# A change to a kernel

A Trainium2 kernel in raw Bass. Each change is traced through the code before it is run; then its result is given, and at the end why.

## The inputs

From the reference program:

~~~python
kernel_name = 'mk_adaln_attn_ffn_d1_seqx_r8_3993b3'
~~~

The reference program's inputs, by name, type and shape:

~~~text
x: float32 [8, 256, 128]
cond_512: float32 [8, 64]
L0_cond_weight: float32 [128, 128]
L0_cond_bias: float32 [128]
L0_cond_affine_w: float32 [128, 64]
L0_cond_affine_b: float32 [128]
L0_attn_Wq: float32 [128, 128]
L0_attn_bq: float32 [128]
L0_attn_Wk: float32 [128, 128]
L0_attn_bk: float32 [128]
L0_attn_Wv: float32 [128, 128]
L0_attn_bv: float32 [128]
L0_attn_Wo: float32 [128, 128]
L0_attn_bo: float32 [128]
L0_cond2_W_dec: float32 [64, 3870]
L0_cond2_b_dec: float32 [3870]
L0_cond2_V: float32 [30, 128]
L0_ffn_w1: float32 [512, 128]
L0_ffn_b1: float32 [512]
L0_ffn_w2: float32 [128, 512]
L0_ffn_b2: float32 [128]
~~~

## The kernel

This version passes the check below.

~~~python
from contextlib import ExitStack
import concourse.bass as bass
from concourse import mybir
ALU = mybir.AluOpType
ACT = mybir.ActivationFunctionType
AX = mybir.AxisListType
F32 = mybir.dt.float32
BF16 = mybir.dt.bfloat16
P = 128
B = 8
L = 256
T = L // P
C = 128
H = 16
D = C // H
W = 64
K = 30
F = 512
NF = F // P
SLOTS = 3
STACK = 6 * D
MROW = STACK
KST = 65
UC = K // 2 * (C + 1)
MASK0 = 65
V_BIAS, V_AFFB, V_BQ, V_BK, V_BV, V_BO, V_B2, V_B1 = 0, 1, 2, 3, 4, 5, 6, 7
NV = V_B1 + NF
def build(nc, xT, condaff, wvecs, wqkvT, rope, rowsb, wdec, mats, vdec, w12, w12n, zeros2, outT):
    with ExitStack() as ctx:
        def sb(name, shape, dt=F32):
            return ctx.enter_context(nc.sbuf_tensor(name, shape, dt))
        def sem(name):
            return ctx.enter_context(nc.semaphore(name))
        X = sb("X", [P, B * L])
        CONDAFF = sb("CONDAFF", [2 * W, 2 * B + C])
        COND, AFF = CONDAFF[0:W, 0:B], CONDAFF[0:W, 2 * B:]
        COND2 = CONDAFF[:, 0:2 * B]
        WVEC = sb("WVEC", [P, NV + C])
        VEC, WM = WVEC[:, 0:NV], WVEC[:, NV:]
        WQKV = sb("WQKV", [P, 3 * C])
        ROPE = sb("ROPE", [P, 2, L])
        ROWSB = sb("ROWSB", [P, 3, P], BF16)
        ROWSQ, ROWSK, IDB = (ROWSB[:, i, :] for i in range(3))
        MATS = sb("MATS", [P, 2 * C])
        VDEC = sb("VDEC", [K, C + B * (C + 1)])
        ID, WO = MATS[:, 0:C], MATS[:, C:]
        VMAT, BDEC = VDEC[:, 0:C], VDEC[:, C:].rearrange("k (b i) -> k b i", b=B)
        W12 = sb("W12", [P, 2, F])
        STY = sb("STY", [P, B])
        STY2 = sb("STY2", [P, B])
        WM2 = sb("WM2", [P, C])
        DEM = sb("DEM", [P, 2, B])
        DCO = sb("DCO", [P, B])
        UDEC = sb("UDEC", [2 * B, UC])
        UT = sb("UT", [K, B, C + 1])
        WB = sb("WB", [P, B, C])
        BB = sb("BB", [P, B])
        SG = sb("SG", [P, 2, F])
        ALPHA = sb("ALPHA", [P, NF + 1])
        XM = sb("XM", [P, 2, L])
        Y1 = sb("Y1", [P, L])
        Y = sb("Y", [P, 2, L])
        QK = sb("QK", [P, 2, L])
        RC = sb("RC", [P, 2, L])
        RS = sb("RS", [P, 2, L])
        RP = sb("RP", [P, 2, 2, L])
        PARTS = sb("PARTS", [P, 2, 3, L], BF16)
        REST = sb("REST", [P, 2, L])
        QS = [sb(f"QS{i}", [P, H, L], BF16) for i in range(SLOTS)]
        KS = [sb(f"KS{i}", [P, H, L], BF16) for i in range(SLOTS)]
        VA = [sb(f"VA{i}", [P, T, H, 32]) for i in range(4)]
        MX = sb("MX", [P, 2, T, H])
        MP = sb("MP", [P, 2, T, 2, 8], BF16)
        NM = sb("NM", [P, 2, L], BF16)
        PX = sb("PX", [P, 12, 1024])
        WDEC = PX[:, 8:10, :].rearrange("p a c -> p (a c)")[:, 0:UC]
        W12N = PX[:, 10, :].rearrange("p (s f) -> p s f", s=2)
        ABS = PX[:, 11, 0:F]
        HS = PX[:, 0:4, :].rearrange("p (s m) (n t) -> p s (m n) t", s=2, n=2)
        O2 = PX[:, 4, :].rearrange("p (s t) -> p s t", s=2)
        OUT = PX[:, 5, :].rearrange("p (s t) -> p s t", s=2)
        OT = sb("OT", [P, 4, L])
        RL = sb("RL", [P, T, H])
        ON = sb("ON", [P, T, C])
        AT = sb("AT", [P, L])
        X1 = sb("X1", [P, B * L])
        FT = sb("FT", [P, 2, 2 * L])
        SCR = [nc.dram_tensor(f"parts{i}", [2, 3, P, L], BF16, kind="Internal").ap() for i in range(2)]
        SCRU = nc.dram_tensor("decoded", [2 * B, UC], F32, kind="Internal").ap()
        PST = [ctx.enter_context(nc.psum_tensor(f"PST{i}", [P, 512], F32)) for i in range(3)]
        PSM = [ctx.enter_context(nc.psum_tensor(f"PSM{i}", [P, 512], F32)) for i in range(3)]
        POUT = ctx.enter_context(nc.psum_tensor("POUT", [P, 512], F32))
        PIN = ctx.enter_context(nc.psum_tensor("PIN", [P, 512], F32))
        PH = [PST[0], PST[1], PST[2], PSM[0]]
        PF = [PSM[1], PSM[2]]
        PWB = [PSM[0], PSM[1], PSM[2]]
        PDEC = [PST[0], PST[1], PST[2], POUT]
        in_first = sem("in_first")
        in_x0 = sem("in_x0")
        in_x = sem("in_x")
        in_qkv = sem("in_qkv")
        in_rope = sem("in_rope")
        in_rows = sem("in_rows")
        in_dec = sem("in_dec")
        in_mats = sem("in_mats")
        in_vdec = sem("in_vdec")
        in_ffn = sem("in_ffn")
        prep = sem("prep")
        prep_psum = sem("prep_psum")
        prep_act = sem("prep_act")
        rows_set = sem("rows_set")
        va_set = sem("va_set")
        xm_ready = sem("xm_ready")
        y_psum = sem("y_psum")
        y1_ready = sem("y1_ready")
        y_ready = sem("y_ready")
        qk_psum = sem("qk_psum")
        qk_sb = sem("qk_sb")
        v_psum = sem("v_psum")
        v_ready = sem("v_ready")
        rope_terms = sem("rope_terms")
        rope_cos = sem("rope_cos")
        rope_ready = sem("rope_ready")
        part1_made = sem("part1_made")
        part_made = sem("part_made")
        scratch = [sem(f"scratch{i}") for i in range(2)]
        stack = [sem(f"stack{i}") for i in range(SLOTS)]
        m_rows = [[sem(f"m_rows{i}{j}") for j in range(2)] for i in range(SLOTS)]
        smax_psum = sem("smax_psum")
        smax_read = sem("smax_read")
        m_hi = sem("m_hi")
        m_parts = sem("m_parts")
        m_psum = sem("m_psum")
        m_sb = sem("m_sb")
        st_psum = sem("st_psum")
        exp_done = sem("exp_done")
        mask_done = sem("mask_done")
        o_psum = sem("o_psum")
        o_sb = sem("o_sb")
        tr_psum = sem("tr_psum")
        rl_ready = sem("rl_ready")
        norm_done = sem("norm_done")
        at_psum = sem("at_psum")
        at_sb = sem("at_sb")
        wo_psum = sem("wo_psum")
        x1_ready = sem("x1_ready")
        dec_psum = sem("dec_psum")
        dec_sb = sem("dec_sb")
        dec_scratch = sem("dec_scratch")
        dec_turned = sem("dec_turned")
        wb_psum = sem("wb_psum")
        ut_ready = sem("ut_ready")
        wb_ready = sem("wb_ready")
        alpha_ready = sem("alpha_ready")
        sign_ready = sem("sign_ready")
        o2_psum = sem("o2_psum")
        o2_sb = sem("o2_sb")
        h_psum = sem("h_psum")
        h_sb = sem("h_sb")
        f_psum = sem("f_psum")
        f_scaled = sem("f_scaled")
        out_ready = sem("out_ready")
        out_stored = [sem(f"out_stored{i}") for i in range(2)]
        def wait(eng, s, n):
            if n > 0:
                eng.wait_ge(s, n)
        N_DEC = -(-UC // 512)
        N_WB = 3
        STACKED = 6
        def stack_value(b):
            n = 0
            for bb in range(b % SLOTS, b + 1, SLOTS):
                n += 16 * (STACKED + (bb >= SLOTS))
            return n
        def unit_of(n):
            half, u = divmod(n, 6)
            return (half, 8 * half + 4 * u, 4, 0) if u < 2 else (half, 8 * half + 2 * (u - 2), 2, 1)
        block = ctx.enter_context(nc.Block())
        @block.sync
        def _(sp):
            sp.dma_start(CONDAFF[:, :], condaff).then_inc(in_first, 16)
            sp.dma_start(WVEC[:, :], wvecs).then_inc(in_first, 16)
            sp.dma_start(X[:, 0:2 * L], xT[:, 0:2 * L]).then_inc(in_x0, 16)
            sp.dma_start(WQKV[:, :], wqkvT).then_inc(in_qkv, 16)
            sp.dma_start(ROWSB[:, :, :], rowsb).then_inc(in_rows, 16)
            sp.dma_start(ROPE[:, :, :], rope).then_inc(in_rope, 16)
            sp.dma_start(WDEC[:, :], wdec).then_inc(in_dec, 16)
            sp.dma_start(X[:, 2 * L:], xT[:, 2 * L:]).then_inc(in_x, 16)
            sp.dma_start(MATS[:, :], mats).then_inc(in_mats, 16)
            sp.dma_start(VDEC[:, :], vdec).then_inc(in_vdec, 16)
            sp.dma_start(W12[:, :, :], w12).then_inc(in_ffn, 16)
            sp.dma_start(W12N[:, :, :], w12n).then_inc(in_ffn, 16)
            def store_parts(b):
                sp.wait_ge(part_made, 3 * (b + 1))
                if b >= 2:
                    sp.wait_ge(stack[(b - 2) % SLOTS], stack_value(b - 2))
                sp.dma_start(SCR[b % 2].rearrange("s n p t -> p (s n) t"),
                             PARTS[:, :, :, :].rearrange("p s n t -> p (s n) t")) \
                    .then_inc(scratch[b % 2], 16)
            def stack_rows(b):
                s = b % SLOTS
                sp.wait_ge(scratch[b % 2], 16 * (b // 2 + 1))
                sp.wait_ge(rows_set, min(2 * (s + 1), 2 * SLOTS))
                if b >= SLOTS:
                    sp.wait_ge(st_psum, 12 * (b - SLOTS + 1))
                    sp.dma_start(QS[s][MROW:MROW + 2, :, :], zeros2).then_inc(stack[s], 16)
                q = SCR[b % 2][0].rearrange("n (d h) t -> (n d) (h t)", d=D)
                k = SCR[b % 2][1].rearrange("n (d h) t -> (n d) (h t)", d=D)
                sp.dma_start(QS[s][0:24, :, :].rearrange("p h t -> p (h t)"), q[0:24]).then_inc(stack[s], 16)
                sp.dma_start(QS[s][24:40, :, :].rearrange("p h t -> p (h t)"), q[0:16]).then_inc(stack[s], 16)
                sp.dma_start(QS[s][40:48, :, :].rearrange("p h t -> p (h t)"), q[0:8]).then_inc(stack[s], 16)
                sp.dma_start(KS[s][0:24, :, :].rearrange("p h t -> p (h t)"),
                             k[0:8].unsqueeze(0).to_broadcast([3, 8, H * L])).then_inc(stack[s], 16)
                sp.dma_start(KS[s][24:40, :, :].rearrange("p h t -> p (h t)"),
                             k[8:16].unsqueeze(0).to_broadcast([2, 8, H * L])).then_inc(stack[s], 16)
                sp.dma_start(KS[s][40:48, :, :].rearrange("p h t -> p (h t)"), k[16:24]).then_inc(stack[s], 16)
            def place_max(b, half):
                s = b % SLOTS
                sp.wait_ge(m_sb, 2 * b + half + 1)
                for part in range(2):
                    sp.dma_start(QS[s][MROW + part:MROW + part + 1, 8 * half:8 * half + 8, :],
                                 NM[8 * part:8 * part + 8, half, :]).then_inc(m_rows[s][half], 16)
            def turn_decoded():
                sp.wait_ge(dec_sb, N_DEC)
                sp.dma_start(SCRU, UDEC[:, :]).then_inc(dec_scratch, 16)
                sp.wait_ge(dec_scratch, 16)
                for a in range(2):
                    sp.dma_start(UT[K // 2 * a:K // 2 * (a + 1), :, :],
                                 SCRU[B * a:B * (a + 1)].rearrange("b (k i) -> k b i", k=K // 2)) \
                        .then_inc(dec_turned, 16)
            for s in range(-3, B + 1):
                if 0 <= s < B:
                    place_max(s, 1)
                if 0 <= s + 2 < B:
                    stack_rows(s + 2)
                if 0 <= s + 1 < B:
                    place_max(s + 1, 0)
                if 0 <= s + 3 < B:
                    store_parts(s + 3)
                if s == 0:
                    turn_decoded()
            for p in range(B // 2):
                sp.wait_ge(out_ready, p + 1)
                sp.dma_start(outT[:, 2 * L * p:2 * L * (p + 1)], OUT[:, p % 2, :]).then_inc(out_stored[p % 2], 16)
            for o in out_stored:
                sp.wait_ge(o, 16 * (B // 4))
        @block.tensor
        def _(pe):
            mm = pe.matmul
            pe.wait_ge(in_first, 32)
            mm(PIN[:, 0:B], AFF[:, :], COND[:, :], start=True, stop=True).then_inc(prep_psum, 1)
            pe.wait_ge(prep, 3)
            mm(PIN[:, B:2 * B], WM2[:, :], STY2[:, :], start=True, stop=True).then_inc(prep_psum, 1)
            def y_product(b):
                pe.wait_ge(xm_ready, b + 1)
                if b == 0:
                    pe.wait_ge(prep, 4)
                else:
                    pe.wait_ge(v_ready, b)
                    wait(pe, m_sb, 2 * (b - 3) + 2)
                mm(PIN[:, 0:L], WM[:, :], XM[:, b % 2, :], start=True, stop=True).then_inc(y_psum, 1)
            def qk_product(b):
                if b == 0:
                    pe.wait_ge(in_qkv, 16)
                pe.wait_ge(y_ready, b + 1)
                mm(PIN[:, 0:L], WQKV[:, 0:C], Y[:, b % 2, :], start=True, stop=True)
                mm(PIN[:, L:2 * L], WQKV[:, C:2 * C], Y[:, b % 2, :], start=True, stop=True) \
                    .then_inc(qk_psum, 1)
            def v_product(b):
                pe.wait_ge(qk_sb, 2 * (b + 1))
                if b >= SLOTS:
                    pe.wait_ge(m_sb, 2 * (b - 2) + 1)
                for t in range(T):
                    m = mm(PIN[:, t * P:(t + 1) * P], Y[:, b % 2, t * P:(t + 1) * P], WQKV[:, 2 * C:],
                           start=True, stop=True)
                m.then_inc(v_psum, 1)
            def scores_for_max(b, n):
                s = b % SLOTS
                _, h0, nh, t = unit_of(n)
                if n == 0:
                    pe.wait_ge(stack[s], stack_value(b))
                wait(pe, smax_read, 12 * b + n - 2)
                out = PSM[(12 * b + n) % 3]
                for i in range(nh):
                    h = h0 + i
                    q = slice(t * P, (t + 1) * P)
                    at = i * (t + 1) * P
                    if t:
                        mm(out[:, at:at + P], QS[s][0:KST, h, q], KS[s][0:KST, h, 0:P], start=True, stop=True)
                        at += P
                    m = mm(out[:, at:at + P], QS[s][:, h, q], KS[s][:, h, q], start=True, stop=True)
                m.then_inc(smax_psum, 1)
            def turn_max(b, half):
                pe.wait_ge(m_parts, 2 * b + half + 1)
                wait(pe, m_sb, 2 * b + half)
                if b == 0 and half == 0:
                    pe.wait_ge(in_rows, 16)
                    pe.wait_ge(v_ready, SLOTS)
                elif half == 0:
                    pe.wait_ge(qk_sb, 2 * min(b + 3, B))
                else:
                    pe.wait_ge(v_ready, min(b + 3, B))
                for t in range(T):
                    m = pe.transpose(PIN[0:16, 384 + 64 * t:448 + 64 * t].bitcast(BF16),
                                     MP[:, half, t, :, :].rearrange("p a h -> p (a h)"),
                                     IDB[:, :])
                m.then_inc(m_psum, 1)
            def scores(b, u):
                s = b % SLOTS
                half, w = divmod(u, 6)
                if w == 0:
                    pe.wait_ge(m_rows[s][half], 32 * (b // SLOTS + 1))
                if b == 0 and u == 0:
                    pe.wait_ge(dec_sb, N_DEC)
                wait(pe, exp_done, 12 * b + u - 2)
                out = PST[(12 * b + u) % 3]
                if w < 4:
                    for i in range(2):
                        h = 8 * half + 2 * w + i
                        m = mm(out[:, i * L:(i + 1) * L], KS[s][0:KST, h, 0:P], QS[s][0:KST, h, :],
                               start=True, stop=True)
                else:
                    for i in range(4):
                        h = 8 * half + 4 * (w - 4) + i
                        m = mm(out[:, i * P:(i + 1) * P], KS[s][0:KST, h, P:L], QS[s][0:KST, h, P:L],
                               start=True, stop=True)
                m.then_inc(st_psum, 1)
            def pv(b, half):
                if half == 0:
                    wait(pe, x1_ready, b)
                    pe.wait_ge(v_ready, b + 1)
                else:
                    pe.wait_ge(o_sb, 2 * b + 1)
                pe.wait_ge(mask_done, 6 * b + 3 * half + 3)
                px = 6 * (b % 2) + 3 * half
                for g in range(2):
                    for j in range(4):
                        h = 8 * half + 4 * g + j
                        mm(POUT[32 * j:32 * j + 32, g * L:(g + 1) * L], VA[b % 4][:, 0, h, :],
                           PX[:, px + g, j * L:(j + 1) * L], start=True, stop=False, skip_group_check=True)
                    for j in range(4):
                        h = 8 * half + 4 * g + j
                        m = mm(POUT[32 * j:32 * j + 32, g * L + P:(g + 1) * L], VA[b % 4][:, 1, h, :],
                               PX[:, px + 2, (4 * g + j) * P:(4 * g + j + 1) * P], start=False, stop=True,
                               skip_group_check=True)
                m.then_inc(o_psum, 1)
            def turn_out(b, t):
                pe.wait_ge(o_sb, 2 * b + 2)
                if t:
                    pe.wait_ge(norm_done, 2 * b + 1)
                for g in range(4):
                    m = pe.transpose(POUT[:, g * P:(g + 1) * P], OT[:, g, t * P:(t + 1) * P], ID[:, :])
                m.then_inc(tr_psum, 1)
            def turn_heads(b):
                pe.wait_ge(norm_done, 2 * b + 2)
                for t in range(T):
                    m = pe.transpose(POUT[:, t * P:(t + 1) * P], ON[:, t, :], ID[:, :])
                m.then_inc(at_psum, 1)
            def out_product(b):
                pe.wait_ge(at_sb, b + 1)
                mm(POUT[:, L:2 * L], WO[:, :], AT[:, :], start=True, stop=True).then_inc(wo_psum, 1)
            def decode(n):
                if n == 0:
                    pe.wait_ge(in_dec, 16)
                cols = slice(512 * n, min(512 * (n + 1), UC))
                mm(PDEC[n][0:2 * B, 0:cols.stop - cols.start], COND2, WDEC[:, cols], start=True, stop=True) \
                    .then_inc(dec_psum, 1)
            def decode_weights():
                pe.wait_ge(in_vdec, 16)
                pe.wait_ge(ut_ready, 1)
                pe.wait_ge(smax_read, 12 * B)
                for b in range(B):
                    mm(PWB[b // 4][:, b % 4 * P:(b % 4 + 1) * P], UT[:, b, 0:C], VMAT, start=True, stop=True)
                mm(PWB[2][:, 0:B], VMAT, UT[:, :, C], start=True, stop=True).then_inc(wb_psum, 1)
            for s in range(-3, 0):
                y_product(s + 3)
                if s > -3:
                    decode(2 * s + 4)
                qk_product(s + 3)
                if s > -3:
                    decode(2 * s + 5)
                v_product(s + 3)
            for tick in range(12):
                scores_for_max(0, tick)
                if tick == 8:
                    turn_max(0, 0)
            for s in range(B):
                if s == B - 1:
                    decode_weights()
                front, big, now, tail = (0 <= x < B for x in (s + 3, s + 1, s, s - 1))
                for tick in range(12):
                    if tick == 1 and now:
                        turn_max(s, 1)
                    if big:
                        scores_for_max(s + 1, tick)
                    if now:
                        scores(s, tick)
                    if tick == 2 and front:
                        y_product(s + 3)
                    if tick == 2 and tail:
                        pv(s - 1, 1)
                    if tick == 4 and front:
                        qk_product(s + 3)
                    if tick == 4 and tail:
                        turn_out(s - 1, 0)
                    if tick == 6 and tail:
                        turn_out(s - 1, 1)
                    if tick == 7 and big:
                        turn_max(s + 1, 0)
                    if tick == 8 and front:
                        v_product(s + 3)
                    if tick == 8 and tail:
                        turn_heads(s - 1)
                    if tick == 10 and tail:
                        out_product(s - 1)
                    if tick == 11 and now:
                        pv(s, 0)
            def o2_product(p):
                if p == 0:
                    pe.wait_ge(wb_ready, N_WB)
                    pe.wait_ge(m_sb, 2 * B)
                else:
                    pe.wait_ge(o2_sb, 2 * p)
                pe.wait_ge(x1_ready, 2 * p + 2)
                for i in range(2):
                    b = 2 * p + i
                    m = mm(PIN[:, i * L:(i + 1) * L], WB[:, b, :], X1[:, b * L:(b + 1) * L],
                           start=True, stop=True)
                m.then_inc(o2_psum, 1)
            def h_products(p):
                if p == 0:
                    pe.wait_ge(sign_ready, 1)
                    pe.wait_ge(exp_done, 12 * B)
                    pe.wait_ge(wb_ready, N_WB)
                pe.wait_ge(o2_sb, 2 * p + 2)
                for n in range(NF):
                    wait(pe, h_sb, NF * (p - 1) + n + 1 if p else 0)
                    mm(PH[n][:, :], SG[:, 0, n * P:(n + 1) * P], O2[:, p % 2, :], start=True, stop=True) \
                        .then_inc(h_psum, 1)
            def f_products(p):
                wait(pe, f_scaled, p - 1)
                for n in range(NF):
                    pe.wait_ge(h_sb, NF * p + n + 1)
                    m = mm(PF[p % 2][:, :], SG[:, 1, n * P:(n + 1) * P], HS[:, p % 2, n, :], start=(n == 0),
                           stop=(n == NF - 1))
                m.then_inc(f_psum, 1)
            o2_product(0)
            pv(B - 1, 1)
            h_products(0)
            turn_out(B - 1, 0)
            o2_product(1)
            h_products(1)
            turn_out(B - 1, 1)
            f_products(0)
            turn_heads(B - 1)
            o2_product(2)
            h_products(2)
            out_product(B - 1)
            f_products(1)
            o2_product(3)
            h_products(3)
            f_products(2)
            f_products(3)
        @block.scalar
        def _(act):
            def modulate(b):
                if b == 0:
                    act.wait_ge(in_x0, 16)
                    act.wait_ge(prep, 1)
                if b == 2:
                    act.wait_ge(in_x, 16)
                wait(act, y_psum, b - 1)
                nc.scalar.activation(XM[:, b % 2, :], X[:, b * L:(b + 1) * L], ACT.Copy,
                                     scale=STY[:, b:b + 1]).then_inc(xm_ready, 1)
            def demodulate(b):
                if b == 0:
                    act.wait_ge(prep, 5)
                act.wait_ge(y_psum, b + 1)
                wait(act, y_ready, b)
                nc.scalar.activation(Y1[:, :], PIN[:, 0:L], ACT.Identity, scale=DCO[:, b:b + 1],
                                     bias=VEC[:, V_BIAS:V_BIAS + 1]).then_inc(y1_ready, 1)
            def take_qk(b):
                act.wait_ge(qk_psum, b + 1)
                wait(act, rope_terms, 2 * b)
                wait(act, rope_cos, b)
                for i, v in ((0, V_BQ), (1, V_BK)):
                    nc.scalar.activation(QK[:, i, :], PIN[:, i * L:(i + 1) * L], ACT.Identity,
                                         bias=VEC[:, v:v + 1]).then_inc(qk_sb, 1)
            def part1(b):
                act.wait_ge(rope_ready, b + 1)
                if b:
                    act.wait_ge(scratch[(b - 1) % 2], 16 * ((b - 1) // 2 + 1))
                nc.scalar.activation(PARTS[:, :, 0, :], RP[:, b % 2, :, :], ACT.Copy).then_inc(part1_made, 1)
            def take_v(b):
                if b == 0:
                    act.wait_ge(va_set, 8)
                act.wait_ge(v_psum, b + 1)
                wait(act, o_psum, 2 * (b - 4) + 2)
                nc.scalar.activation(VA[b % 4][:, :, :, 0:D],
                                     PIN[:, 0:L].rearrange("p (t h d) -> p t h d", t=T, d=D),
                                     ACT.Copy).then_inc(v_ready, 1)
            def exponent(b, u):
                act.wait_ge(st_psum, 12 * b + u + 1)
                if b >= 2:
                    act.wait_ge(o_psum, 2 * (b - 2) + u // 6 + 1)
                nc.scalar.activation(PX[:, 6 * (b % 2) + u // 2, 512 * (u % 2):512 * (u % 2) + 512],
                                     PST[(12 * b + u) % 3][:, :], ACT.Exp, scale=float(D) ** -0.5) \
                    .then_inc(exp_done, 1)
            def take_out(b, half):
                act.wait_ge(o_psum, 2 * b + half + 1)
                wait(act, tr_psum, 2 * b)
                nc.scalar.activation(OT[:, 2 * half:2 * half + 2, :].rearrange("p g t -> p (g t)"),
                                     POUT[:, :], ACT.Copy).then_inc(o_sb, 1)
            def take_heads(b):
                act.wait_ge(at_psum, b + 1)
                wait(act, wo_psum, b)
                nc.scalar.activation(AT[:, :], POUT[:, 0:L], ACT.Identity,
                                     bias=VEC[:, V_BV:V_BV + 1]).then_inc(at_sb, 1)
            def take_decoded(n):
                act.wait_ge(dec_psum, n + 1)
                cols = slice(512 * n, min(512 * (n + 1), UC))
                nc.scalar.activation(UDEC[:, cols], PDEC[n][0:2 * B, 0:cols.stop - cols.start], ACT.Copy) \
                    .then_inc(dec_sb, 1)
            def take_max(b, half):
                act.wait_ge(m_psum, 2 * b + half + 1)
                if b:
                    act.wait_ge(m_rows[(b - 1) % SLOTS][half], 32 * ((b - 1) // SLOTS + 1))
                nc.scalar.activation(NM[0:16, half, :], PIN[0:16, 384:512].bitcast(BF16), ACT.Copy) \
                    .then_inc(m_sb, 1)
            act.wait_ge(prep, 4)
            nc.scalar.activation(DEM[:, 1, :], DEM[:, 0, :], ACT.Sqrt).then_inc(prep_act, 1)
            modulate(0)
            modulate(1)
            for b in range(SLOTS):
                demodulate(b)
                take_qk(b)
                take_v(b)
                if b < 2:
                    modulate(b + 2)
                part1(b)
                if b:
                    take_decoded(2 * b - 2)
                    take_decoded(2 * b - 1)
            act.wait_ge(in_ffn, 32)
            nc.scalar.activation(SG[:, :, :], W12[:, :, :], ACT.Sign).then_inc(sign_ready, 1)
            for n in range(NF):
                nc.scalar.activation(ABS[:, n * P:(n + 1) * P], W12N[:, 0, n * P:(n + 1) * P], ACT.Abs,
                                     scale=1.0 / C, accum_out=ALPHA[:, n:n + 1]).then_inc(alpha_ready, 1)
            act.wait_ge(alpha_ready, NF)
            nc.scalar.activation(ABS[:, :], W12N[:, 1, :], ACT.Abs, scale=1.0 / F,
                                 accum_out=ALPHA[:, NF:NF + 1]).then_inc(alpha_ready, 1)
            take_max(0, 0)
            for s in range(B):
                front, big, now, tail = (0 <= x < B for x in (s + 3, s + 1, s, s - 1))
                for tick in range(12):
                    if tick == 0 and tail:
                        take_out(s - 1, 0)
                    if tick == 1 and s + 4 < B:
                        modulate(s + 4)
                    if tick == 2 and now:
                        take_max(s, 1)
                    if tick == 3 and front:
                        demodulate(s + 3)
                    if tick == 3 and tail:
                        take_out(s - 1, 1)
                    if tick == 5 and front:
                        take_qk(s + 3)
                    if tick == 8 and big:
                        take_max(s + 1, 0)
                    if tick == 9 and tail:
                        take_heads(s - 1)
                    if tick == 9 and front:
                        take_v(s + 3)
                        part1(s + 3)
                    if now:
                        exponent(s, tick)
            def hidden(p, n):
                act.wait_ge(h_psum, NF * p + n + 1)
                wait(act, f_psum, p - 1)
                nc.scalar.activation(HS[:, p % 2, n, :], PH[n][:, :], ACT.Gelu, scale=ALPHA[:, n:n + 1],
                                     bias=VEC[:, V_B1 + n:V_B1 + n + 1]).then_inc(h_sb, 1)
            take_out(B - 1, 0)
            take_out(B - 1, 1)
            act.wait_ge(alpha_ready, NF + 1)
            for p in range(B // 2):
                for n in range(NF):
                    hidden(p, n)
                if p == 1:
                    take_heads(B - 1)
        @block.gpsimd
        def _(pool):
            for i in range(4):
                pool.memset(VA[i][:, :, :, D:32], 0.0).then_inc(va_set, 1)
            pool.wait_ge(va_set, 4)
            for i in range(4):
                pool.memset(VA[i][:, :, :, D:D + 1], 1.0).then_inc(va_set, 1)
            def cosine(b):
                if b == 0:
                    pool.wait_ge(in_rope, 16)
                pool.wait_ge(qk_sb, 2 * b + 2)
                wait(pool, rope_ready, b)
                pool.tensor_tensor(RC[:, :, :], QK[:, :, :], ROPE[:, 0, :].unsqueeze(1).to_broadcast([P, 2, L]),
                                   ALU.mult).then_inc(rope_cos, 1)
            def split(b):
                pool.wait_ge(part1_made, b + 1)
                pool.tensor_tensor(REST[:, :, :], RP[:, b % 2, :, :], PARTS[:, :, 0, :], ALU.subtract) \
                    .then_inc(part_made, 1)
                pool.wait_ge(part_made, 3 * b + 1)
                pool.tensor_scalar(PARTS[:, :, 1, :], REST[:, :, :], 1.0, 1.0, ALU.mult, ALU.mult) \
                    .then_inc(part_made, 1)
                pool.wait_ge(part_made, 3 * b + 2)
                pool.tensor_tensor(PARTS[:, :, 2, :], REST[:, :, :], PARTS[:, :, 1, :], ALU.subtract) \
                    .then_inc(part_made, 1)
            def causal(b, u):
                pool.wait_ge(exp_done, 12 * b + 2 * u + 2)
                px = PX[:, 6 * (b % 2) + u, :]
                if u % 3 < 2:
                    v, n = px.rearrange("p (h q) -> p h q", h=4)[:, :, 0:P], 4
                else:
                    v, n = px.rearrange("p (h q) -> p h q", h=8), 8
                pool.affine_select(out=v, in_=v, compare_op=ALU.is_ge, fill=0.0, base=0,
                                   pattern=[[0, n], [1, P]], channel_multiplier=-1).then_inc(mask_done, 1)
            for b in range(SLOTS):
                cosine(b)
                split(b)
            def add_decoder_bias():
                pool.wait_ge(in_vdec, 16)
                pool.wait_ge(dec_turned, 32)
                pool.tensor_tensor(UT[:, :, :], UT[:, :, :], BDEC, ALU.add).then_inc(ut_ready, 1)
            for s in range(B):
                front = s + 3 < B
                if s == 2:
                    add_decoder_bias()
                for tick in range(12):
                    if tick == 6 and front:
                        cosine(s + 3)
                    if tick == 10 and front:
                        split(s + 3)
                    if tick % 2 == 1:
                        causal(s, tick // 2)
        @block.vector
        def _(dve):
            v = nc.vector
            dve.wait_ge(in_first, 32)
            dve.wait_ge(prep_psum, 1)
            v.tensor_scalar(STY[:, :], PIN[:, 0:B], float(W) ** -0.5, VEC[:, V_AFFB:V_AFFB + 1],
                            ALU.mult, ALU.add).then_inc(prep, 1)
            dve.wait_ge(prep, 1)
            v.tensor_tensor(STY2[:, :], STY[:, :], STY[:, :], ALU.mult).then_inc(prep, 1)
            v.tensor_tensor(WM2[:, :], WM[:, :], WM[:, :], ALU.mult).then_inc(prep, 1)
            dve.wait_ge(prep_psum, 2)
            v.tensor_scalar(DEM[:, 0, :], PIN[:, B:2 * B], 1e-8, None, ALU.add).then_inc(prep, 1)
            dve.wait_ge(prep_act, 1)
            v.reciprocal(DCO[:, :], DEM[:, 1, :]).then_inc(prep, 1)
            def set_rows(i):
                if i == 0:
                    dve.wait_ge(in_rows, 16)
                for S, R in ((QS, ROWSQ), (KS, ROWSK)):
                    v.tensor_copy(S[i][:, :, :].rearrange("p h (t q) -> p (h t) q", q=P),
                                  R[:, :].unsqueeze(1).to_broadcast([P, H * T, P])).then_inc(rows_set, 1)
            def clip(b):
                dve.wait_ge(y1_ready, b + 1)
                wait(dve, v_psum, b - 1)
                v.tensor_scalar(Y[:, b % 2, :], Y1[:, :], 256.0, -256.0, ALU.min, ALU.max) \
                    .then_inc(y_ready, 1)
            def rope_sine(b, side):
                if b == 0:
                    dve.wait_ge(in_rope, 16)
                dve.wait_ge(qk_sb, 2 * b + 2)
                wait(dve, rope_ready, b)
                a, o = (64, 0) if side == 0 else (0, 64)
                v.tensor_tensor(RS[o:o + 64, :, :], QK[a:a + 64, :, :],
                                ROPE[a:a + 64, 1, :].unsqueeze(1).to_broadcast([64, 2, L]), ALU.mult) \
                    .then_inc(rope_terms, 1)
            def rope_sum(b):
                dve.wait_ge(rope_terms, 2 * b + 2)
                dve.wait_ge(rope_cos, b + 1)
                wait(dve, part_made, 3 * (b - 1))
                v.tensor_tensor(RP[:, b % 2, :, :], RC[:, :, :], RS[:, :, :], ALU.add).then_inc(rope_ready, 1)
            def reduce_max(b, n):
                _, h0, nh, t = unit_of(n)
                dve.wait_ge(smax_psum, 12 * b + n + 1)
                if n == 0:
                    wait(dve, m_parts, 2 * (b - 1))
                v.tensor_reduce(MX[:, b % 2, t, h0:h0 + nh],
                                PSM[(12 * b + n) % 3][:, :].rearrange("p (h k) -> p h k", h=nh), AX.X, ALU.max) \
                    .then_inc(smax_read, 1)
            def split_max(b, half):
                dve.wait_ge(smax_read, 12 * b + 6 * half + 6)
                wait(dve, m_psum, 2 * (b - 1) + half + 1)
                mx = MX[:, b % 2, :, 8 * half:8 * half + 8]
                v.tensor_scalar(MP[:, half, :, 0, :], mx, -1.0, None, ALU.mult).then_inc(m_hi, 1)
                dve.wait_ge(m_hi, 2 * b + half + 1)
                v.scalar_tensor_tensor(out=MP[:, half, :, 1, :], in0=mx, scalar=-1.0,
                                       in1=MP[:, half, :, 0, :], op0=ALU.mult, op1=ALU.subtract) \
                    .then_inc(m_parts, 1)
            def normalise(b, t):
                dve.wait_ge(tr_psum, 2 * b + t + 1)
                wait(dve, at_psum, b)
                o = POUT[:, :].rearrange("p (h c) -> p h c", c=32)
                v.reciprocal(RL[:, t, :], o[:, :, D]).then_inc(rl_ready, 1)
                dve.wait_ge(rl_ready, 2 * b + t + 1)
                v.tensor_tensor(ON[:, t, :].rearrange("p (h d) -> p h d", d=D), o[:, :, 0:D],
                                RL[:, t, :].unsqueeze(2).to_broadcast([P, H, D]), ALU.mult) \
                    .then_inc(norm_done, 1)
            def residual(b):
                dve.wait_ge(wo_psum, b + 1)
                v.scalar_tensor_tensor(out=X1[:, b * L:(b + 1) * L], in0=POUT[:, L:2 * L],
                                       scalar=VEC[:, V_BO:V_BO + 1], in1=X[:, b * L:(b + 1) * L],
                                       op0=ALU.add, op1=ALU.add).then_inc(x1_ready, 1)
            def take_weights():
                dve.wait_ge(wb_psum, 1)
                for i in range(2):
                    v.tensor_copy(WB[:, 4 * i:4 * i + 4, :], PWB[i][:, :].rearrange("p (b e) -> p b e", b=4)) \
                        .then_inc(wb_ready, 1)
                v.tensor_copy(BB[:, :], PWB[2][:, 0:B]).then_inc(wb_ready, 1)
            for b in range(SLOTS):
                clip(b)
                set_rows(b)
                rope_sine(b, 0)
                rope_sine(b, 1)
                rope_sum(b)
            for n in range(12):
                reduce_max(0, n)
                if n == 5:
                    split_max(0, 0)
            for s in range(B):
                front, big, now, tail = (0 <= x < B for x in (s + 3, s + 1, s, s - 1))
                for tick in range(12):
                    if tick == 2 and s == B - 1:
                        take_weights()
                    if tick == 0 and now:
                        split_max(s, 1)
                    if tick == 6 and big:
                        split_max(s + 1, 0)
                    if tick == 3 and front:
                        clip(s + 3)
                    if tick in (5, 7) and tail:
                        normalise(s - 1, (tick - 5) // 2)
                    if tick in (6, 7) and front:
                        rope_sine(s + 3, tick - 6)
                    if tick == 9 and front:
                        rope_sum(s + 3)
                    if tick == 11 and tail:
                        residual(s - 1)
                    if big:
                        reduce_max(s + 1, tick)
            def take_o2(p):
                dve.wait_ge(o2_psum, p + 1)
                wait(dve, h_psum, NF * (p - 1))
                for i in range(2):
                    b = 2 * p + i
                    v.tensor_scalar(O2[:, p % 2, i * L:(i + 1) * L], PIN[:, i * L:(i + 1) * L],
                                    BB[:, b:b + 1], None, ALU.add).then_inc(o2_sb, 1)
            def finish(p):
                dve.wait_ge(f_psum, p + 1)
                v.tensor_scalar(FT[:, p % 2, :], PF[p % 2][:, :], ALPHA[:, NF:NF + 1],
                                VEC[:, V_B2:V_B2 + 1], ALU.mult, ALU.add).then_inc(f_scaled, 1)
                dve.wait_ge(f_scaled, p + 1)
                wait(dve, out_stored[p % 2], 16 * (p // 2))
                v.tensor_tensor(OUT[:, p % 2, :], FT[:, p % 2, :], X1[:, 2 * L * p:2 * L * (p + 1)],
                                ALU.add).then_inc(out_ready, 1)
            take_o2(0)
            normalise(B - 1, 0)
            take_o2(1)
            normalise(B - 1, 1)
            finish(0)
            take_o2(2)
            residual(B - 1)
            finish(1)
            take_o2(3)
            finish(2)
            finish(3)
def kernel(**inputs):
    import numpy as np
    import concourse.bacc as bacc
    from concourse.bass_utils import run_bass_kernel_spmd as run
    a = {k: np.asarray(v) for k, v in inputs.items()}
    bf = np.dtype("bfloat16")
    order = np.arange(C).reshape(H, D).T.reshape(-1)
    wq, wk = a["L0_attn_Wq"][order], a["L0_attn_Wk"][order]
    theta = np.float32(1250) ** (np.float32(-2.0) * np.arange(D // 2, dtype=np.float32) / np.float32(D))
    theta = np.concatenate([theta, theta]).astype(np.float32)
    angle = np.arange(1, L + 1, dtype=np.float32)[None, :] * np.repeat(theta, H)[:, None]
    sign = np.where(np.arange(C) < C // 2, 1.0, -1.0).astype(np.float32)[:, None]
    rope = np.stack([np.cos(angle), sign * np.sin(angle)], axis=1).astype(np.float32)
    rowsq, rowsk = np.zeros((P, P)), np.zeros((P, P))
    rowsk[MROW:MROW + 2] = 1.0
    i = np.arange(P)
    for r in range(32):
        rowsq[MASK0 + r] = np.where(i // 4 == r, 2.0 ** (-42.0 * (i % 4)), 0.0)
        rowsk[MASK0 + r] = np.where(i // 4 == r, -(2.0 ** (-12 + 42.0 * (i % 4))), 0.0)
    for r in range(1, 32):
        rowsq[MASK0 + 31 + r] = i // 4 < r
        rowsk[MASK0 + 31 + r] = np.where(i // 4 == r, -(2.0 ** 60), 0.0)
    col = lambda v: v.reshape(-1, P).T
    vecs = np.concatenate([col(a["L0_cond_bias"]), col(a["L0_cond_affine_b"]), col(a["L0_attn_bq"][order]),
                           col(a["L0_attn_bk"][order]), col(a["L0_attn_bv"]), col(a["L0_attn_bo"]),
                           col(a["L0_ffn_b2"]), col(a["L0_ffn_b1"])], axis=1)
    condaff = np.zeros((2 * W, 2 * B + C), np.float32)
    condaff[:W, :B] = condaff[W:, B:2 * B] = a["cond_512"].T
    condaff[:W, 2 * B:] = a["L0_cond_affine_w"].T
    bdec = np.broadcast_to(a["L0_cond2_b_dec"].reshape(C + 1, K).T[:, None], (K, B, C + 1))
    arrays = {
        "xT": a["x"].reshape(B * L, C).T,
        "condaff": condaff,
        "wvecs": np.concatenate([vecs, a["L0_cond_weight"].T], axis=1),
        "wqkvT": np.concatenate([wq, wk, a["L0_attn_Wv"]], axis=0).T,
        "rope": rope,
        "rowsb": np.stack([rowsq, rowsk, np.eye(P)], axis=1).astype(bf),
        "wdec": a["L0_cond2_W_dec"].reshape(W, C + 1, 2, K // 2).transpose(2, 0, 3, 1).reshape(2 * W, UC),
        "mats": np.concatenate([np.eye(P, dtype=np.float32), a["L0_attn_Wo"].T], axis=1),
        "vdec": np.concatenate([a["L0_cond2_V"], bdec.reshape(K, -1)], axis=1),
        "w12": np.stack([a["L0_ffn_w1"].T, a["L0_ffn_w2"].T.reshape(NF, P, C).transpose(1, 0, 2)
                         .reshape(P, F)], axis=1),
        "w12n": np.stack([a["L0_ffn_w1"].reshape(NF, P, C).transpose(1, 0, 2).reshape(P, F),
                          a["L0_ffn_w2"]], axis=1),
        "zeros2": np.zeros((2, H, L), bf),
    }
    arrays = {k: np.ascontiguousarray(v) for k, v in arrays.items()}
    nc = bacc.Bacc("TRN2", target_bir_lowering=False, num_devices=1)
    args = [nc.dram_tensor(k, v.shape, mybir.dt.from_np(v.dtype), kind="ExternalInput").ap()
            for k, v in arrays.items()]
    out = nc.dram_tensor("outT", (C, B * L), F32, kind="ExternalOutput").ap()
    build(nc, *args, out)
    r = run(nc, [arrays], core_ids=[0])
    return r.results[0]["outT"].T.reshape(B, L, C)
~~~

## The check

Each version is built for the chip and then run in the instruction-level simulator with its race detector on. The run must end, and the outputs must be finite and agree with the reference within bounds. A version can fail by a data race, a semaphore race, a deadlock, NaN or inf, wrong values, a read of memory that it has not written, or a refusal by the build. The simulator fills memory that was never written with NaN and refuses most reads of bytes that still belong to an earlier tile.

## Change 1, to the kernel above

~~~diff
--- before.py
+++ after.py
@@ -237,7 +237,7 @@
                     place_max(s + 1, 0)
                 if 0 <= s + 3 < B:
                     store_parts(s + 3)
-                if s == 0:
+                if s == B - 4:
                     turn_decoded()
             for p in range(B // 2):
                 sp.wait_ge(out_ready, p + 1)
@@ -257,19 +257,22 @@
                     pe.wait_ge(prep, 4)
                 else:
                     pe.wait_ge(v_ready, b)
-                    wait(pe, m_sb, 2 * (b - 3) + 2)
+                if b >= SLOTS:
+                    pe.wait_ge(m_sb, 2 * (b - SLOTS) + 2)
                 mm(PIN[:, 0:L], WM[:, :], XM[:, b % 2, :], start=True, stop=True).then_inc(y_psum, 1)
             def qk_product(b):
                 if b == 0:
                     pe.wait_ge(in_qkv, 16)
                 pe.wait_ge(y_ready, b + 1)
+                if b >= SLOTS:
+                    pe.wait_ge(m_sb, 2 * (b - SLOTS) + 2)
                 mm(PIN[:, 0:L], WQKV[:, 0:C], Y[:, b % 2, :], start=True, stop=True)
                 mm(PIN[:, L:2 * L], WQKV[:, C:2 * C], Y[:, b % 2, :], start=True, stop=True) \
                     .then_inc(qk_psum, 1)
             def v_product(b):
                 pe.wait_ge(qk_sb, 2 * (b + 1))
                 if b >= SLOTS:
-                    pe.wait_ge(m_sb, 2 * (b - 2) + 1)
+                    pe.wait_ge(m_sb, 2 * (b - SLOTS) + 3)
                 for t in range(T):
                     m = mm(PIN[:, t * P:(t + 1) * P], Y[:, b % 2, t * P:(t + 1) * P], WQKV[:, 2 * C:],
                            start=True, stop=True)
@@ -325,25 +328,26 @@
                         m = mm(out[:, i * P:(i + 1) * P], KS[s][0:KST, h, P:L], QS[s][0:KST, h, P:L],
                                start=True, stop=True)
                 m.then_inc(st_psum, 1)
-            def pv(b, half):
-                if half == 0:
-                    wait(pe, x1_ready, b)
-                    pe.wait_ge(v_ready, b + 1)
-                else:
-                    pe.wait_ge(o_sb, 2 * b + 1)
-                pe.wait_ge(mask_done, 6 * b + 3 * half + 3)
+            def pv(b, half, g):
+                if g == 0:
+                    if half == 0:
+                        wait(pe, x1_ready, b)
+                        pe.wait_ge(v_ready, b + 1)
+                    else:
+                        pe.wait_ge(o_sb, 2 * b + 1)
+                    pe.wait_ge(mask_done, 6 * b + 3 * half + 3)
                 px = 6 * (b % 2) + 3 * half
-                for g in range(2):
-                    for j in range(4):
-                        h = 8 * half + 4 * g + j
-                        mm(POUT[32 * j:32 * j + 32, g * L:(g + 1) * L], VA[b % 4][:, 0, h, :],
-                           PX[:, px + g, j * L:(j + 1) * L], start=True, stop=False, skip_group_check=True)
-                    for j in range(4):
-                        h = 8 * half + 4 * g + j
-                        m = mm(POUT[32 * j:32 * j + 32, g * L + P:(g + 1) * L], VA[b % 4][:, 1, h, :],
-                               PX[:, px + 2, (4 * g + j) * P:(4 * g + j + 1) * P], start=False, stop=True,
-                               skip_group_check=True)
-                m.then_inc(o_psum, 1)
+                for j in range(4):
+                    h = 8 * half + 4 * g + j
+                    mm(POUT[32 * j:32 * j + 32, g * L:(g + 1) * L], VA[b % 4][:, 0, h, :],
+                       PX[:, px + g, j * L:(j + 1) * L], start=True, stop=False, skip_group_check=True)
+                for j in range(4):
+                    h = 8 * half + 4 * g + j
+                    m = mm(POUT[32 * j:32 * j + 32, g * L + P:(g + 1) * L], VA[b % 4][:, 1, h, :],
+                           PX[:, px + 2, (4 * g + j) * P:(4 * g + j + 1) * P], start=False, stop=True,
+                           skip_group_check=True)
+                if g == 1:
+                    m.then_inc(o_psum, 1)
             def turn_out(b, t):
                 pe.wait_ge(o_sb, 2 * b + 2)
                 if t:
@@ -387,34 +391,37 @@
             for s in range(B):
                 if s == B - 1:
                     decode_weights()
-                front, big, now, tail = (0 <= x < B for x in (s + 3, s + 1, s, s - 1))
+                front, big, tail = s + 3 < B, s + 1 < B, s > 0
                 for tick in range(12):
-                    if tick == 1 and now:
+                    if tick == 1:
                         turn_max(s, 1)
+                    if tick == 7 and big:
+                        turn_max(s + 1, 0)
                     if big:
                         scores_for_max(s + 1, tick)
-                    if now:
-                        scores(s, tick)
                     if tick == 2 and front:
                         y_product(s + 3)
                     if tick == 2 and tail:
-                        pv(s - 1, 1)
+                        pv(s - 1, 1, 0)
+                    if tick == 2 and tail:
+                        pv(s - 1, 1, 1)
                     if tick == 4 and front:
                         qk_product(s + 3)
                     if tick == 4 and tail:
                         turn_out(s - 1, 0)
                     if tick == 6 and tail:
                         turn_out(s - 1, 1)
-                    if tick == 7 and big:
-                        turn_max(s + 1, 0)
                     if tick == 8 and front:
                         v_product(s + 3)
                     if tick == 8 and tail:
                         turn_heads(s - 1)
                     if tick == 10 and tail:
                         out_product(s - 1)
-                    if tick == 11 and now:
-                        pv(s, 0)
+                    if tick == 11:
+                        pv(s, 0, 0)
+                    if tick == 11:
+                        pv(s, 0, 1)
+                    scores(s, tick)
             def o2_product(p):
                 if p == 0:
                     pe.wait_ge(wb_ready, N_WB)
@@ -445,7 +452,8 @@
                            stop=(n == NF - 1))
                 m.then_inc(f_psum, 1)
             o2_product(0)
-            pv(B - 1, 1)
+            pv(B - 1, 1, 0)
+            pv(B - 1, 1, 1)
             h_products(0)
             turn_out(B - 1, 0)
             o2_product(1)
@@ -551,13 +559,13 @@
                                  accum_out=ALPHA[:, NF:NF + 1]).then_inc(alpha_ready, 1)
             take_max(0, 0)
             for s in range(B):
-                front, big, now, tail = (0 <= x < B for x in (s + 3, s + 1, s, s - 1))
+                front, big, tail = s + 3 < B, s + 1 < B, s > 0
                 for tick in range(12):
                     if tick == 0 and tail:
                         take_out(s - 1, 0)
                     if tick == 1 and s + 4 < B:
                         modulate(s + 4)
-                    if tick == 2 and now:
+                    if tick == 2:
                         take_max(s, 1)
                     if tick == 3 and front:
                         demodulate(s + 3)
@@ -571,9 +579,9 @@
                         take_heads(s - 1)
                     if tick == 9 and front:
                         take_v(s + 3)
+                    if tick == 9 and front:
                         part1(s + 3)
-                    if now:
-                        exponent(s, tick)
+                    exponent(s, tick)
             def hidden(p, n):
                 act.wait_ge(h_psum, NF * p + n + 1)
                 wait(act, f_psum, p - 1)
@@ -629,7 +637,7 @@
                 pool.tensor_tensor(UT[:, :, :], UT[:, :, :], BDEC, ALU.add).then_inc(ut_ready, 1)
             for s in range(B):
                 front = s + 3 < B
-                if s == 2:
+                if s == B - 2:
                     add_decoder_bias()
                 for tick in range(12):
                     if tick == 6 and front:
@@ -725,20 +733,22 @@
                 if n == 5:
                     split_max(0, 0)
             for s in range(B):
-                front, big, now, tail = (0 <= x < B for x in (s + 3, s + 1, s, s - 1))
+                front, big, tail = s + 3 < B, s + 1 < B, s > 0
                 for tick in range(12):
-                    if tick == 2 and s == B - 1:
-                        take_weights()
-                    if tick == 0 and now:
+                    if tick == 0:
                         split_max(s, 1)
+                    if tick == 3 and front:
+                        clip(s + 3)
+                    if tick == 5 and tail:
+                        normalise(s - 1, 0)
                     if tick == 6 and big:
                         split_max(s + 1, 0)
-                    if tick == 3 and front:
-                        clip(s + 3)
-                    if tick in (5, 7) and tail:
-                        normalise(s - 1, (tick - 5) // 2)
-                    if tick in (6, 7) and front:
-                        rope_sine(s + 3, tick - 6)
+                    if tick == 6 and front:
+                        rope_sine(s + 3, 0)
+                    if tick == 7 and tail:
+                        normalise(s - 1, 1)
+                    if tick == 7 and front:
+                        rope_sine(s + 3, 1)
                     if tick == 9 and front:
                         rope_sum(s + 3)
                     if tick == 11 and tail:
~~~

### Trace

1. The hunks in order.
- SP: `if s == 0:` becomes `if s == B - 4:` around `turn_decoded()`. Touches UDEC, SCRU, UT, dec_sb, dec_scratch, dec_turned.
- PE products: in y_product the m_sb wait leaves the `else` and becomes `if b >= SLOTS`; qk_product gains the same m_sb wait; v_product's wait is written as `2 * (b - SLOTS) + 3`. Bank PIN.
- PE `pv(b, half, g)`: the g loop becomes an argument. POUT, VA, PX, o_psum.
- PE main loop: `now` dropped, turn_max(s + 1, 0) moved ahead of scores_for_max, pv called twice, scores moved to the end of the tick.
- PE tail: pv(B - 1, 1) becomes two calls.
- ACT main loop: `now` dropped, take_v and part1 under separate ifs.
- Pool: add_decoder_bias moves from s == 2 to s == B - 2.
- DVE main loop: the `take_weights()` lines are removed, clip and normalise reordered against split_max, normalise and rope_sine unrolled by tick.

2. SP, `if s == B - 4`, that is s = 4. Before it SP has run place_max(4,1), stack_rows(6), place_max(5,0), store_parts(7). store_parts(7) waits part_made 24, which Pool reaches with split(7) at s = 4, tick 10. Then `sp.wait_ge(dec_sb, N_DEC)`: UC = 15 * 129 = 1935, N_DEC = 4, and ACT's four take_decoded calls run in the prologue, so it is met long before. UDEC is a tensor of its own with no later writer. dec_scratch 16 comes from SP's own DMA, and each UT half adds 16 to dec_turned, 32 in all. Could Pool, waiting at s = 6 for dec_turned 32, hold up what SP needs? SP needs at most Pool's split(7) at s = 4, which is earlier in Pool's stream. No cycle.

3. Pool, `if s == B - 2: add_decoder_bias()`. It waits in_vdec 16 and dec_turned 32, then raises ut_ready to 1. Its only reader is decode_weights on PE at s = 7, behind `pe.wait_ge(ut_ready, 1)`. Pool issues it before causal(6, 0), so PE at s = 7 needs no Pool work that waits on PE's s = 7. UT is written by the DMA, then Pool, then read by PE, each behind a full semaphore count.

4. y_product: for b = 1 and 2 the old helper had 2 * (b - 3) + 2 = -2 and 0, so no wait was issued; for b = 3 it is 2, for b = 7 it is 10, the same as the new value. v_product: 2 * (b - 3) + 3 = 2b - 3, and the old 2 * (b - 2) + 1 = 2b - 3. Equal. qk_product for b = 3 waits m_sb 2, already seen by y_product(3) on the same queue. Nothing changes in PIN's protection.

5. pv split. With g = 0 the waits are issued; g = 1 follows immediately in every call site (ticks 2 and 11 and the tail), and `if g == 1: m.then_inc(o_psum, 1)` gives one increment per half, as exponent and take_out count. The matmuls and their start flags keep their order: for each g the starting matmuls on four quadrants, then the second ones with start=False. The second g's start=True clears written bits of the bank's quadrant, but g = 0 has already finished its accumulation by then: MATMULs complete in program order, as the Trainium skill says on TensorE, and bits are cleared, not data.

6. PE main loop: do the moves make a cycle? Take s = 0.
- Tick 2: y_product(3) waits m_sb 2, from ACT's take_max(0,1) at its tick 2, after exponent(0,0) and (0,1). scores(0,0) and (0,1) are issued in PE ticks 0 and 1. Met.
- Tick 7: turn_max(1,0), now before scores_for_max(1,7), waits m_parts 3. DVE's split_max(1,0) at tick 6 needs smax_read 18, that is reduce_max(1,0..5), whose scores_for_max were issued in ticks 0 to 5. It also waits qk_sb 8, from take_qk(3) at ACT tick 5 behind exponent(0,4). Met.
- Tick 8: v_product(3) waits m_sb 3, from take_max(1,0) at ACT tick 8 behind exponent(0,7); scores(0,7) was issued in PE tick 7. Met.
- Tick 11: pv(0,0) now precedes scores(0,11). It waits mask_done 3, which needs exp_done 6, scores up to tick 5. Met.

A middle trip, s = 4, tick 2: pv(3,1,0) waits o_sb 7 from ACT's tick 0 and mask_done 24, from exp_done 48 of the previous trip. Tick 11: pv(4,0,0) waits x1_ready 4, from residual(3) on DVE at tick 11. That needs out_product(3) at PE tick 10, whose at_sb 4 comes at ACT tick 9 behind exponent(4,8). scores(4,8) is issued in tick 8. Met.

7. ACT: `now` was always true for s in range(B), so the guard's removal alters nothing. take_v then part1 keep their order. modulate and the rest stay.

8. DVE reorder. clip (tick 3) and split_max (tick 6) are in different ticks, so their order is unchanged. normalise(s - 1, 0) is tick 5 and normalise(s - 1, 1) tick 7; (5-5)//2 = 0 and (7-5)//2 = 1 agree. rope_sine sides 0 and 1 at ticks 6 and 7 agree. At tick 7 normalise still precedes rope_sine.

9. DVE removal. The lines
`if tick == 2 and s == B - 1:` / `take_weights()`
go. Is the call put back elsewhere? The added lines of that hunk are tick 0, clip, normalise, rope_sine, normalise, rope_sine; 10 context plus 12 added lines give the header's 22, so nothing is omitted. It is the last hunk. The DVE tail starts with take_o2(0) and has no take_weights. The function is still defined, but has no caller.

10. What depended on it: take_weights is the only incrementer of wb_ready (two copies to WB, one to BB, three in all = N_WB). It is also the only waiter on wb_psum and the only writer of WB and BB. PE's tail opens with o2_product(0), p == 0: `pe.wait_ge(wb_ready, N_WB)`. wb_ready stays 0, so PE stops there.

11. Follow the others. pv(7,1) stands behind o2_product(0) on PE, so o_psum ends at 15. ACT's take_out(7,0) waits 15 and passes; take_out(7,1) waits 16 and stalls. DVE stalls in take_o2(0) at `dve.wait_ge(o2_psum, 1)`. SP waits out_ready 1, which finish(0) never gives. Pool finishes. No engine left can raise wb_ready.

12. Could something fail before that? Up to s = 7 the chains traced above are ordered as the waits demand. decode_weights writes PSM banks after `smax_read, 12 * B`, with 96 reached in DVE's s = 6. WB is never read, since the wait before it never passes, so uninitialised memory is not reached. The stall is certain on every schedule: PE at wb_ready >= 3, with DVE, ACT and SP behind it. The forecast is a hang.

Verdict before the run: it deadlocks (chance of passing: 2 in 100).

### Result

The version deadlocked.

~~~text
DeadlockException: Deadlock detected!
simulate(): machine quiescent with 7 timeline(s) still parked — deadlock:
  Core 0: PE is stuck at I-1656 (EventSemaphore, just before kernel.py:434): wb_ready (Sem163) is 0 and must be >= 3. Nothing found on this core adds to it.
  Core 0: ACT is stuck at I-2291 (EventSemaphore, just before kernel.py:520): o_psum (Sem148) is 15 and must be >= 16. PE I-1676 (Matmult, kernel.py:346) would add 1, but comes 19 instructions after I-1656, where PE is stuck.
  Core 0: SP is stuck at I-214 (DMACopy, kernel.py:244): out_ready (Sem172) is 0 and must be >= 1. DVE I-3015 (TensorTensor, kernel.py:771) would add 1, but comes 11 instructions after I-2997, where DVE is stuck; 3 more instructions would add to it.
  Core 0: DVE is stuck at I-2997 (TensorScalarPtr, kernel.py:763): o2_psum (Sem166) is 0 and must be >= 1. PE I-1658 (Matmult, kernel.py:434) would add 1, but comes 2 instructions after I-1656, where PE is stuck; 3 more instructions would add to it.
  Core 0: PL is stuck at I-3054 (EventSemaphore, just after kernel.py:629): barrier_Pool_Activation_PE_DVE_SP_gather (Sem96) is 0 and must be >= 4. ACT I-3045 (Drain, just after kernel.py:588) would add 1, but comes 31 instructions after I-2291, where ACT is stuck; 3 more instructions would add to it.
~~~

## Trying a fix

Steps 9 and 10 found this: no caller of `take_weights()` remains, so `wb_ready` is 0 where PE's `o2_product(0)` needs 3. ACT's `o_psum` at 15 of 16, SP's `out_ready` and DVE's `o2_psum` at 0 of 1 follow, as step 11 has it.

~~~diff
--- before.py
+++ after.py
@@ -738,4 +738,6 @@
                     if tick == 0:
                         split_max(s, 1)
+                    if tick == 2 and s == B - 1:
+                        take_weights()
                     if tick == 3 and front:
                         clip(s + 3)
~~~

The call supplies the three increments of `wb_ready` and writes WB and BB before `take_o2(0)`. It waits for `wb_psum` 1, which PE raises at the start of s = 7 after `ut_ready` 1 and `smax_read` 96, both from s = 6. Tick 2 lies after `split_max(7, 1)`, which PE needs at its tick 1. The risk is a race in the restored call or in the tail behind the stalled waits, which the deadlock hid; the recounted waits show none. Chance of passing: 94 in 100.

The patched version passed the check.

The pass confirms that restoring the call clears the wait in `o2_product(0)`, and that no race or wrong value lay behind it in the check; the patched version was not run on a chip. This cures the fault: the semaphore now follows real writes of WB and BB. Only the deletion is taken back; the reordered loops and the later decoder turn stay. By the code's order, directly before `take_o2(0)` would also do, untested.

## Why change 1 failed

The deciding rule comes from the code: a wait whose semaphore is never incremented never ends. Before the change, DVE's call at tick 2 of the last pass supplied the increments, each attached to a copy out of PSUM, so PE's wait also covered the data. A chip would hang too; the Trainium skill on debugging hangs lists an unsatisfiable set of semaphore waits as a usual cause.

The trace in hindsight. Steps 9 to 11 decided it.

Step 3 is false in "PE at s = 7 needs no Pool work that waits on PE's s = 7". `pv(7, 0, 0)` waits mask_done 45, which needs `causal(7, 2)`, which waits exp_done 90, which needs `scores(7, 5)` from PE's s = 7. That order is satisfiable, since the scores are issued at tick 5 and pv at tick 11.

Step 11's "Pool finishes" holds for its kernel code only: the message shows PL stuck at the closing barrier, at 0 of 4. Step 9's list of added lines leaves out `front, big, tail = s + 3 < B, s + 1 < B, s > 0`, which its count of 12 includes; the finding that no `take_weights()` call is added stands.

The deadlocked run already settles that PE passes its main loop, so the moved waits of steps 2 to 6 do not block there. The patched version's pass shows that the rest of the change holds in the check.

To carry over. When a change reorders a per-tick schedule, match every removed call against the added lines, and for each one missing list the semaphores that it increments and the waits whose counts can no longer be reached without it.
